# Hand-synchronised five-engine kernel for a max-aggregating graph layer with residual and layer norm: top-k neighbour search, row gathers, transposes, matmul and normalisation

A Trainium2 kernel in raw Bass, reviewed for correctness before it was run.

## The reference

~~~python
import numpy as np
import jax
import jax.numpy as jnp
def _softmax(x, axis=-1):
    return jax.nn.softmax(x, axis=axis)
def _gelu(x):
    return jax.nn.gelu(x, approximate=True)
def _silu(x):
    return jax.nn.silu(x)
def _sigmoid(x):
    return jax.nn.sigmoid(x)
def _layernorm(x, axis=-1, eps=1e-5):
    m = jnp.mean(x, axis=axis, keepdims=True)
    v = jnp.var(x, axis=axis, keepdims=True)
    return (x - m) / jnp.sqrt(v + eps)
def _scatter_add(tgt, idx, src, axis=0):
    return tgt.at[idx].add(src)
def _segment_sum(src, seg, n):
    return jax.ops.segment_sum(src, seg, n)
kernel_name = 'mk_adj_resnorm_d1_adj_256_bc86ed'
def setup_inputs(seed: int = 0):
    np.random.seed(seed)
    _w = jnp.asarray
    def _rec_inputs():
        import jax
        import jax.numpy as jnp
        _gk = jax.random.key(seed)
        x = -0.0005146 + 1 * jax.random.normal(jax.random.fold_in(_gk, 1), (8, 2048, 256), jnp.float32)
        _a = jax.random.bernoulli(jax.random.fold_in(_gk, 2), 0.00390625, (8, 2048, 2048))
        _a = jnp.logical_or(_a, jnp.swapaxes(_a, -1, -2))
        _a = jnp.logical_or(_a, jnp.eye(2048, dtype=bool))
        adj = _a.astype(jnp.int32)
        return x, adj
    x, adj = _rec_inputs()
    def _L0_gnn_setup():
        import jax, jax.numpy as jnp
        import numpy as np
        B, N, C, OUT, S = (4, 2048, 256, 256, 25)
        DENSITY = 0.008
        key = jax.random.key(seed)
        kA, kX, kW = jax.random.split(key, 3)
        A = jax.random.bernoulli(kA, DENSITY, (B, N, N)).astype(jnp.int32)
        X = jax.random.normal(kX, (B, N, C), dtype=jnp.float32)
        W = jax.random.normal(kW, (2 * C, OUT), dtype=jnp.float32) * np.float32(1.0 / np.sqrt(2 * C))
        b = jnp.zeros((OUT,), dtype=jnp.float32)
        return {'A': A, 'X': X, 'W': W, 'b': b}
    _L0_gnn_all = _L0_gnn_setup()
    _L0_gnn_in = {k: v for k, v in _L0_gnn_all.items() if k in ('W', 'b', )}
    del _L0_gnn_all
    return {
        "x": x,
        "adj": adj,
        "L0_gnn_W": _L0_gnn_in["W"],
        "L0_gnn_b": _L0_gnn_in["b"],
    }
def reference(x, adj, L0_gnn_W, L0_gnn_b):
    import jax
    import jax.numpy as jnp
    def _L0_gnn_ref(A, X, W, b):
        import jax, jax.numpy as jnp
        import numpy as np
        B, N, C, OUT, S = (4, 2048, 256, 256, 25)
        DENSITY = 0.008
        mask = A != 0
        neg_inf = jnp.float32(-jnp.inf)
        pri = -jnp.arange(N, dtype=jnp.float32)
        scores = jnp.where(mask, pri, neg_inf)
        vals, idx = jax.lax.top_k(scores, S)
        valid = vals > neg_inf
        feats = jax.vmap(lambda x, i: x[i])(X, idx)
        feats = jnp.where(valid[..., None], feats, neg_inf)
        agg = feats.max(axis=2)
        degree = mask.sum(axis=-1)
        agg = jnp.where((degree <= S)[..., None], jnp.maximum(agg, 0.0), agg)
        h = jnp.concatenate([X, agg], axis=-1)
        out = jax.nn.relu(jnp.einsum('bnf,fo->bno', h, W) + b)
        return out
    x = _layernorm(x + _L0_gnn_ref(adj, x, L0_gnn_W, L0_gnn_b), axis=-1)
    return x
_drawn_inputs = setup_inputs
def setup_inputs(seed=0):
    import zlib
    import numpy as np
    out = dict(_drawn_inputs(seed))
    spreads = {'L0_gnn_b': (0.0, 0.1)}
    factors = {}
    for name, (base, spread) in spreads.items():
        noise = np.random.default_rng([zlib.crc32(name.encode()), seed]).standard_normal(out[name].shape)
        drawn = base * np.exp(spread * noise) if base else spread * noise
        out[name] = jnp.asarray(drawn.astype(out[name].dtype))
    for name, factor in factors.items():
        out[name] = (out[name] * factor).astype(out[name].dtype)
    return out
~~~

## The kernel

A first version; none has passed the check yet.

The kernel walks 128 tiles of 128 nodes. For each tile, VectorE turns the adjacency rows into descending position scores, extracts the first 32 neighbours, and GpSimd gathers the first 25 feature rows for a max reduction. TensorE transposes features and aggregates and multiplies them by the weights with the bias folded in. VectorE and ScalarE then apply ReLU, the residual and the layer norm. The stages run one or two tiles behind each other, with double or fourfold buffers guarded by counting semaphores that start with credits, and the middle 124 tiles run in hardware loops unrolled by four.

~~~python
from contextlib import ExitStack
import concourse.bass as bass
from concourse import mybir
from concourse.alu_op_type import AluOpType as ALU
P = 128
S = 25
TOP = 32
U = 4
EPS = 1e-5
BIG = 3.0e38
ACT = mybir.ActivationFunctionType
F32 = mybir.dt.float32
I32 = mybir.dt.int32
AX_X = mybir.AxisListType.X
def build(nc: bass.Bass, x: bass.AP, adj: bass.AP, w: bass.AP, bias: bass.AP, out: bass.AP):
    B, N, C = x.shape
    OUT = w.shape[1]
    NT = B * N // P
    TPB = N // P
    KC = C // P
    LAST = NT + 2
    x_rows = x.rearrange("b n c -> (b n) c")
    adj_rows = adj.rearrange("b n m -> (b n) m")
    out_rows = out.rearrange("b n c -> (b n) c")
    with ExitStack() as ctx:
        def sb(name, shape, dt=F32):
            return ctx.enter_context(nc.sbuf_tensor(name, shape, dt))
        def pb(name, shape, dt=F32):
            return ctx.enter_context(nc.psum_tensor(name, shape, dt))
        def sem(name):
            return ctx.enter_context(nc.semaphore(name))
        adj_sb = sb("adj_sb", [P, 2, N], I32)
        x_sb = sb("x_sb", [P, U, C])
        score = sb("score", [P, N])
        place = sb("place", [P, N])
        idx_base = sb("idx_base", [P, NT])
        top = sb("top", [P, 2, TOP])
        filled = sb("filled", [P, TOP])
        idx = sb("idx", [P, 2, TOP], I32)
        floor = sb("floor", [P, 2, 2])
        gath = sb("gath", [P, 2, S, C])
        agg = sb("agg", [P, 2, C])
        hT = sb("hT", [P, 2, 2 * KC, P])
        w_sb = sb("w_sb", [P, 2 * KC, OUT])
        bias_sb = sb("bias_sb", [1, OUT])
        ones = sb("ones", [1, P])
        ident = sb("ident", [P, P])
        z = sb("z", [P, 2, OUT])
        stats = sb("stats", [P, 6])
        mv = sb("mv", [P, 2, 2])
        eps_sb = sb("eps_sb", [P, 1])
        std = sb("std", [P, 2])
        scale = sb("scale", [P, 2, 2])
        res = sb("res", [P, 2, OUT])
        ps_t = [pb(f"ps_t{i}", [P, 2 * KC, P]) for i in range(2)]
        ps_y = [pb(f"ps_y{i}", [P, OUT]) for i in range(2)]
        adj_in = [sem(f"adj_in{i}") for i in range(2)]
        x_in = [sem(f"x_in{i}") for i in range(U)]
        w_in = sem("w_in")
        out_done = [sem(f"out_done{i}") for i in range(2)]
        gath_in = [sem(f"gath_in{i}") for i in range(2)]
        const_z = sem("const_z")
        const_p = sem("const_p")
        adj_free = sem("adj_free")
        x_free = sem("x_free")
        idx_ready = sem("idx_ready")
        gath_free = sem("gath_free")
        gath_begun = sem("gath_begun")
        agg_ready = sem("agg_ready")
        hT_psum = sem("hT_psum")
        hT_ready = sem("hT_ready")
        y_ready = sem("y_ready")
        var_ready = sem("var_ready")
        std_ready = sem("std_ready")
        scale_ready = sem("scale_ready")
        res_ready = sem("res_ready")
        dve_step = sem("dve_step")
        block = ctx.enter_context(nc.Block())
        def steps(eng, step, last):
            for u in range(U):
                step(0, u)
            with eng.Fori(1, NT // U) as i:
                for u in range(U):
                    step(i, u)
            for s in range(NT, last):
                step(NT // U, s - NT)
        def lagged(i, u, lag):
            if isinstance(i, int):
                t = U * i + u - lag
                return divmod(t, U) if 0 <= t < NT else None
            return (i, u - lag) if u >= lag else (i - 1, u - lag + U)
        def tile(i, u):
            return U * i + u
        def use(i, u):
            return U // 2 * i + u // 2
        @block.sync
        def _(sp):
            sp.dma_start(w_sb[:], w.rearrange("(k p) o -> p k o", p=P)).then_inc(w_in, 16)
            sp.dma_start(bias_sb[:], bias.rearrange("(a o) -> a o", a=1)).then_inc(w_in, 16)
            def step(i, u):
                if lagged(i, u, 0) is None:
                    return
                t = tile(i, u)
                sp.wait_ge(adj_free, t + 1)
                sp.dma_start(adj_sb[:, u % 2, :], adj_rows[bass.ds(t * P, P), :]).then_inc(adj_in[u % 2], 16)
                sp.wait_ge(x_free, t + 1)
                sp.dma_start(x_sb[:, u, :], x_rows[bass.ds(t * P, P), :]).then_inc(x_in[u], 16)
            steps(sp, step, NT)
        @block.gpsimd
        def _(pool):
            pool.memset(ident[:], 0.0).then_inc(const_z, 1)
            pool.wait_ge(const_z, 1)
            pool.affine_select(out=ident[:], in_=ident[:], compare_op=ALU.not_equal, fill=1.0, base=0,
                               pattern=[[-1, P]], channel_multiplier=1).then_inc(const_p, 1)
            pool.memset(ones[:], 1.0).then_inc(const_p, 1)
            pool.iota(place[:], pattern=[[-1, N]], base=N, channel_multiplier=0,
                      allow_small_or_imprecise_dtypes=True).then_inc(const_p, 1)
            pool.iota(idx_base[:], pattern=[[N, B], [0, TPB]], base=N, channel_multiplier=0,
                      allow_small_or_imprecise_dtypes=True).then_inc(const_p, 1)
            pool.memset(eps_sb[:], EPS).then_inc(const_p, 1)
            def step(i, u):
                t = tile(i, u)
                pool.wait_ge(idx_ready, t + 1)
                pool.wait_ge(gath_free, t + 1)
                pool.sem_inc(gath_begun, 1)
                for k in range(S):
                    pool.indirect_dma_start(
                        out=gath[:, u % 2, k, :], out_offset=None, in_=x_rows,
                        in_offset=bass.IndirectOffsetOnAxis(ap=idx[:, u % 2, k:k + 1], axis=0),
                    ).then_inc(gath_in[u % 2], 16)
            steps(pool, step, NT)
        @block.vector
        def _(dve):
            for _ in range(2):
                dve.sem_inc(adj_free, 1)
                dve.sem_inc(gath_free, 1)
            for _ in range(U):
                dve.sem_inc(x_free, 1)
            dve.wait_ge(const_p, 4)
            def extract(i, u):
                t, b = tile(i, u), u % 2
                n = 0
                def then(ins):
                    nonlocal n
                    n += 1
                    ins.then_inc(dve_step, 1)
                    dve.wait_ge(dve_step, n)
                dve.wait_ge(adj_in[b], 16 * (use(i, u) + 1))
                then(dve.scalar_tensor_tensor(out=score[:], in0=adj_sb[:, b, :], scalar=0.0, in1=place[:],
                                              op0=ALU.not_equal, op1=ALU.mult))
                dve.sem_inc(adj_free, 1)
                for r in range(TOP // 8):
                    eight = top[:, b, 8 * r:8 * r + 8]
                    then(dve.max(out=eight, in_=score[:]))
                    if r < TOP // 8 - 1:
                        then(dve.match_replace(out=score[:], in_to_replace=eight, in_values=score[:], imm_value=0.0))
                then(dve.scalar_tensor_tensor(out=filled[:], in0=top[:, b, :], scalar=0.0,
                                              in1=top[:, b, 0:1].broadcast_to((P, TOP)),
                                              op0=ALU.is_equal, op1=ALU.mult))
                then(dve.tensor_tensor(filled[:], filled[:], top[:, b, :], ALU.add))
                then(dve.tensor_scalar(filled[:], filled[:], 1.0, -1.0, ALU.max, ALU.mult))
                then(dve.tensor_scalar(floor[:, b, 0:1], top[:, b, S:S + 1], 0.0, -BIG, ALU.is_gt, ALU.mult))
                then(dve.tensor_scalar(floor[:, b, 1:2], top[:, b, 0:1], 0.0, BIG, ALU.is_gt, ALU.mult))
                then(dve.tensor_scalar(idx[:, b, :], filled[:], idx_base[:, bass.ds(t, 1)], None, ALU.add))
                dve.sem_inc(idx_ready, 1)
                dve.sem_clear(dve_step)
            def reduce(i, u):
                t, b = tile(i, u), u % 2
                dve.wait_ge(gath_in[b], 16 * S * (use(i, u) + 1))
                dve.wait_ge(y_ready, t + 1)
                dve.tensor_reduce(agg[:, b, :], gath[:, b, :, :].rearrange("p k c -> p c k"), AX_X,
                                  ALU.max).then_inc(gath_free, 1)
                dve.wait_ge(gath_free, t + 3)
                dve.tensor_scalar(agg[:, b, :], agg[:, b, :], floor[:, b, 0:1], floor[:, b, 1:2],
                                  ALU.max, ALU.min).then_inc(agg_ready, 1)
            def residual(i, u):
                t, b = tile(i, u), u % 2
                dve.wait_ge(y_ready, t + 3)
                dve.wait_ge(res_ready, t + 1)
                dve.scalar_tensor_tensor(out=z[:, b, :], in0=ps_y[b][:], scalar=0.0, in1=x_sb[:, u, :],
                                         op0=ALU.max, op1=ALU.add).then_inc(x_free, 1)
                dve.wait_ge(x_free, t + U + 1)
                dve.bn_stats(out=stats[:], in_=z[:, b, :]).then_inc(dve_step, 1)
                dve.wait_ge(dve_step, 1)
                dve.bn_aggr(out=mv[:, b, :], in_=stats[:]).then_inc(dve_step, 1)
                dve.wait_ge(dve_step, 2)
                dve.sem_inc(var_ready, 1)
                dve.sem_clear(dve_step)
            def scales(i, u):
                t, b = tile(i, u), u % 2
                dve.wait_ge(std_ready, t + 1)
                dve.reciprocal(scale[:, b, 0:1], std[:, b:b + 1]).then_inc(dve_step, 1)
                dve.wait_ge(dve_step, 1)
                dve.scalar_tensor_tensor(out=scale[:, b, 1:2], in0=mv[:, b, 0:1], scalar=-1.0,
                                         in1=scale[:, b, 0:1], op0=ALU.mult, op1=ALU.mult).then_inc(dve_step, 1)
                dve.wait_ge(dve_step, 2)
                dve.sem_inc(scale_ready, 1)
                dve.sem_clear(dve_step)
            def step(i, u):
                now, one, two = (lagged(i, u, k) for k in range(3))
                if two:
                    residual(*two)
                if now:
                    extract(*now)
                if one:
                    reduce(*one)
                if two:
                    scales(*two)
            steps(dve, step, LAST)
        @block.scalar
        def _(act):
            for _ in range(2):
                act.sem_inc(res_ready, 1)
                act.sem_inc(hT_ready, 1)
            def columns(i, u):
                t, b = tile(i, u), u % 2
                act.wait_ge(hT_psum, t + 1)
                act.wait_ge(y_ready, t + 1)
                act.copy(hT[:, b, :, :], ps_t[b][:]).then_inc(hT_ready, 1)
            def deviation(i, u):
                t, b = tile(i, u), u % 2
                act.wait_ge(var_ready, t + 1)
                act.activation(std[:, b:b + 1], mv[:, b, 1:2], ACT.Sqrt, bias=eps_sb[:, 0:1]).then_inc(std_ready, 1)
            def normalise(i, u):
                t, b = tile(i, u), u % 2
                act.wait_ge(scale_ready, t + 1)
                if not isinstance(i, int) or i > 0 or u >= 2:
                    act.wait_ge(out_done[b], 16 * use(i, u))
                act.activation(res[:, b, :], z[:, b, :], ACT.Identity, bias=scale[:, b, 1:2],
                               scale=scale[:, b, 0:1]).then_inc(res_ready, 1)
                act.wait_ge(res_ready, t + 3)
                act.dma_start(out_rows[bass.ds(t * P, P), :], res[:, b, :]).then_inc(out_done[b], 16)
            def step(i, u):
                one, two = lagged(i, u, 1), lagged(i, u, 2)
                if two:
                    deviation(*two)
                if one:
                    columns(*one)
                if two:
                    normalise(*two)
            act.wait_ge(const_p, 5)
            steps(act, step, LAST)
            for o in out_done:
                act.wait_ge(o, 16 * NT // 2)
        @block.tensor
        def _(pe):
            for _ in range(2):
                pe.sem_inc(y_ready, 1)
            pe.wait_ge(const_p, 4)
            pe.wait_ge(w_in, 32)
            def step(i, u):
                if lagged(i, u, 1) is None:
                    return
                i, u = lagged(i, u, 1)
                t, b = tile(i, u), u % 2
                pe.wait_ge(hT_ready, t + 1)
                pe.wait_ge(x_in[u], 16 * (i + 1))
                for c in range(KC):
                    pe.transpose(ps_t[b][:, c, :], x_sb[:, u, c * P:(c + 1) * P], ident[:])
                pe.wait_ge(agg_ready, t + 1)
                for c in range(KC):
                    last = pe.transpose(ps_t[b][:, KC + c, :], agg[:, b, c * P:(c + 1) * P], ident[:])
                last.then_inc(hT_psum, 1)
                if not (isinstance(i, int) and i == 0 and u < 2):
                    pe.wait_ge(x_free, t + U - 1)
                pe.matmul(ps_y[b][:], ones[:], bias_sb[:], start=True, stop=False)
                pe.wait_ge(hT_ready, t + 3)
                for c in range(2 * KC):
                    last = pe.matmul(ps_y[b][:], hT[:, b, c, :], w_sb[:, c, :], start=False, stop=(c == 2 * KC - 1))
                last.then_inc(y_ready, 1)
            steps(pe, step, NT + 1)
_INS = ["x", "adj", "L0_gnn_W", "L0_gnn_b"]
def kernel(**inputs):
    import numpy as _np
    import concourse.bacc as _bacc
    from concourse import mybir as _mybir
    from concourse.bass_utils import run_bass_kernel_spmd as _run
    nc = _bacc.Bacc("TRN2", target_bir_lowering=False, num_devices=1)
    arrays, args = {}, []
    for name in _INS:
        a = _np.ascontiguousarray(inputs[name])
        arrays[f"in_{name}_dram"] = a
        args.append(nc.dram_tensor(f"in_{name}_dram", a.shape, _mybir.dt.from_np(a.dtype), kind="ExternalInput").ap())
    shape = tuple(inputs["x"].shape)
    args.append(nc.dram_tensor("out_0_dram", shape, _mybir.dt.float32, kind="ExternalOutput").ap())
    build(nc, *args)
    r = _run(nc, [arrays], core_ids=[0])
    return r.results[0]["out_0_dram"]
~~~

## The check

The check is the build for the chip, then a run in the instruction-level simulator with its race detector on. The run must end, and the outputs must be finite and agree with the reference within bounds. The ways it can end:

A. it passes
B. a data race: two accesses to the same memory (SBUF, PSUM or DRAM) that nothing orders, a PSUM bank conflict among them
C. a semaphore race: a wait that different increments can meet, or an increment or clear that is not ordered with a wait and can change what the wait sees
D. deadlock or hang: instructions wait on each other for ever, whether the build finds the cycle, the simulator stops, or the run times out
E. NaN or inf turns up in an output or on the way
F. wrong values: finite, but they differ from the reference by more than the check allows
G. a read of memory that was never written or still holds another tile's data, or an access out of bounds
H. the build refuses the kernel: no space, an operand or instruction that the hardware rules do not allow, or a check of the builder such as low-precision accumulation
I. the chip stops the program with an error

## The review, before the run

**Loop shape.** NT is 128, U is 4, and `Fori(1, 32)` covers tiles 4 to 127. The prologue has i=0, and the tail runs steps 128 and 129. `lagged(32, 0, 1)` gives (31, 3) and `lagged(32, 1, 2)` gives (31, 3), so every stage sees each tile exactly once. The tuple (0, 0) is truthy, so `if two:` does not lose tile 0.

**Input buffers.**
- `adj_sb`: two credits plus one per extract. `wait_ge(adj_free, t + 1)` means extract(t-2) has read the slot. `adj_in[b]` for t+2 cannot rise before the wait for t has passed.
- `x_sb`: four credits; the load of t needs residual(t-4). That residual waited `y_ready` for its own tile, so PE's transposes of the slot are also finished. The residual's own read of x is ordered through PE's `x_in[u]` wait.

**Gather.**
- `gath[b]` is refilled only after reduce(t-2), by `wait_ge(gath_free, t + 1)`.
- The 25 DMAs share `gath_in[b]`, but the wait is for the full 400·(use+1), and the next use of that semaphore starts only after the reduction. The largest value is 25600.
- `idx[b]` is rewritten in extract(t+2). DVE ran reduce(t) one step earlier and waited for all of t's gathers there.
- `gath_begun` is incremented and never awaited, which suggests a missing wait. What it could protect (`idx`, `gath`, `floor`) is already ordered by `gath_in`, `gath_free` and DVE order, so it appears redundant.

**Aggregate and transposes.**
- `agg[b]`: the reduction waits `y_ready` ≥ t+1, hence matmul(t-2) and its earlier transposes. The in-place clamp waits `gath_free` ≥ t+3, which is 2 credits plus t+1 reductions.
- `ps_t[b]`: PE waits `hT_ready` ≥ t+1, hence ACT's copy(t-2). Each tensor is exactly 2 KiB, one bank.
- `hT[b]`: ACT waits `y_ready` ≥ t+1 before overwriting; PE waits `hT_ready` ≥ t+3 before reading.

**`ps_y` banks.** Each tensor is 1 KiB, so the two might share a bank. The Trainium skill's PSUM page says two engines on the same bank and quadrant collide even on disjoint columns. Here PE's matmul(t) follows `agg_ready` ≥ t+1, which comes from reduce(t). DVE runs reduce(t) after residual(t-1), and that residual waits for its own read. No overlap is possible even in a shared bank. The `start=True` bias matmul clears bits only after the neighbouring group has closed.

**Norm buffers.** `z[b]` and `scale[b]` wait on `res_ready` ≥ t+1, which is normalise(t-2). `std` and `mv` are ordered by `var_ready` and `std_ready`. `res[b]` waits `out_done[b]` ≥ 16·use. The final wait of 1024 is 64 stores of 16.

**`dve_step`.** Only DVE increments, waits and clears it. Every clear follows a wait for the full count. Same-engine read-after-write is always covered by a wait, as the Trainium skill's VectorE page requires.

**`const_p`.** All five increments come from Pool in program order. PE and DVE need at most the first four, and ACT needs all five for `eps_sb`.

**Deadlock.** The DVE step order is residual(t-1), extract(t+1), reduce(t), scales(t-1). ACT's order is deviation(t-1), columns(t), normalise(t-1). Columns(t) needs reduce(t), which needs residual(t-1), extract(t+1) and the gathers. Scales(t-1) needs deviation(t-1), which ACT runs first. No cycle was found.

**Values.** `place` is N-j and lies in 1..2048, so the maximum gives the smallest indices first. Empty slots take the first neighbour, and `idx_base` minus that value is N·b+j. The 26th score decides degree > 25: the floor is -3e38 there, otherwise -0.0. Degree 0 is clamped to 0. All of this is finite and matches the reference. The weight layout `(k p) o` matches the concatenation order. Index columns 0 to 24 are all written before use.

**Space and operands.** SBUF use is about 100 KiB per partition. The residual has one PSUM input. The transposes are fp32 throughout.

**Least trust.** The builder's acceptance of the less usual operands deserves the least trust: the two-level `iota` into the 2-D `idx_base`, the register-offset pointer scalar `idx_base[:, bass.ds(t, 1)]`, and register-valued waits. The unused `gath_begun` comes next.

Chances: A 0.64, B 0.07, C 0.08, D 0.04, E 0.01, F 0.04, G 0.02, H 0.09, I 0.01.

Forecast: A

## The result

The version passed the check.

## Why

The run shows one thing: this version builds, finishes, trips no race report and agrees with the reference. No earlier try and no run with a part left out is printed, so the reasons below come from the code. Every "would break" below is not run.

**Completion, not issue.** `dve.sem_inc(adj_free, 1)`, `dve.sem_inc(idx_ready, 1)`, `dve.sem_inc(var_ready, 1)` and `dve.sem_inc(scale_ready, 1)` are separate increments, not attached to the producing instruction. The Trainium skill's PSUM page says that such a sequencer increment does not prove that earlier engine work has completed. Apart from the starting credits, each one here follows a `dve.wait_ge(dve_step, ...)` for the last instruction it speaks for. Without that wait, `adj_free` could let SP overwrite `adj_sb` while the score was still being computed.

**Credits.** `y_ready` starts at 2 and gains one per tile, so it reaches t+3 when matmul(t) ends. `dve.wait_ge(y_ready, t + 1)` in the reduction therefore means matmul(t-2), and `t + 3` in the residual means the tile's own product. `hT_ready` and `res_ready` count the same way. `x_free` starts at 4, so `sp.wait_ge(x_free, t + 1)` means residual(t-4). One credit too many would let a slot be refilled one tile early.

**PSUM.** The two `ps_y` tensors are 1 KiB each, and whether they share a bank is not shown. It does not matter. PE's matmul(t) follows `pe.wait_ge(agg_ready, t + 1)`. The clamp that satisfies it comes after residual(t-1) in the DVE order, and that residual has already waited for its own read through `dve.wait_ge(x_free, t + U + 1)`. PE's own `pe.wait_ge(x_free, t + U - 1)` reaches only residual(t-2), the same slot. If `reduce` stood before `residual` in the DVE step, residual(t-1) could read one tensor while PE wrote the other; in a shared bank that would be a conflict.

**`floor`.** The clamp of tile t reads `floor[:, b, ...]`, and extract(t+2) rewrites it. The clamp increments `agg_ready`, which DVE never awaits directly. In the DVE step, however, `residual(*two)` precedes `extract(*now)`. Residual(t) waits for `y_ready` ≥ t+3, hence for matmul(t), which waited for that clamp.

**Gathers.** All 25 DMAs of a tile share `gath_in[b]`, and the reduction waits for the full `16 * S * (use(i, u) + 1)`. The next use of that semaphore begins only after the reduction, through `gath_free`. Any smaller threshold could pass while some gather was still in flight.

**Stores.** Each `out_done[b]` has at most one store in flight. The last wait, `16 * NT // 2`, is 1024, which is 64 stores of 16.

**Values.** Positive scores N-j are distinct, so each `match_replace` removes exactly the positive scores among the eight found; a zero among them is replaced by zero. Indices stay at or below 16383, exact in fp32. Empty slots repeat the first neighbour, which cannot change a maximum. The 26th score, `top[:, b, S:S + 1]`, separates degree 25 from degree 26; using S-1 there would mistake degree 25 for more.

**Not settled.** `gath_begun` has no waiter, and nothing read in the code needs one; a version without it was not run. `pe.wait_ge(x_free, t + U - 1)` also appears redundant, because `agg_ready` already implies more.

## On a chip

A simulator pass does not show the accuracy of `ACT.Sqrt` on silicon: the skill's ScalarE page gives `sqrt` a loose generation budget of 65536 ULP, measured at up to 58 ULP in [1,2), and advises checking it. A simulator pass shows nothing about how long the 3200 small gathers issued from GpSimd take; that count is from the code, and no chip run is shown.

## The review in hindsight

The forecast was right. Its most careful step was the work on `ps_y`: rather than assume separate banks, the review supposed a shared bank and followed `agg_ready` back to residual(t-1) and its own completion wait. Turning the credits into tile numbers did the same for `hT`, `ps_t` and `x_sb`.

One closure was looser than it looked. The review listed `floor` among the things "already ordered by `gath_in`, `gath_free` and DVE order". `gath_free` is incremented by the reduction, before the clamp that reads `floor`, so it does not cover that read, and neither does `gath_in`. One semaphore chain that does cover it is clamp, `agg_ready`, matmul, `y_ready`, and then the wait at the head of `residual`, which stands before `extract` in the step. The conclusion stands: DVE order is part of that route, but the two semaphores the review named are not.

The operands it trusted least, the two-level `iota` and the register-offset scalar, were accepted by the build. The semaphore without a waiter was rightly treated as harmless.

## What to carry to other kernels

In a hand-synchronised pipeline, translate every credit-based wait into "which tile has finished", and check both the same slot and the neighbouring slot that might share a PSUM bank. Where an increment is a separate sequencer instruction, look for a wait on the producing instruction just before it. For each small side buffer, name the exact semaphore chain from its last reader to its next writer, because the order of stages within a step may be what supplies it.
